# A change to a kernel

A Trainium2 kernel in Tile for eight cores. Each change is traced through the code before it is run; then its result is given, and at the end why.

## The inputs

From the reference program:

~~~python
kernel_name = 'mk_prb_d1_jaxref_r8_d39e0a'
~~~

The reference program's inputs, by name, type and shape, before any split over the cores:

~~~text
L0_attn_x: bfloat16 [4, 1024, 128]
L0_attn_w_qkv: bfloat16 [384, 128]
L0_attn_w_proj: bfloat16 [128, 128]
L0_attn_b_proj: bfloat16 [128]
L0_attn_rpe_q_table: bfloat16 [16, 8, 63]
L0_attn_rpe_k_table: bfloat16 [16, 8, 63]
L0_attn_rpe_v_table: bfloat16 [16, 63, 8]
L0_ffn_gate_w: bfloat16 [64, 128]
L0_ffn_gate_b: bfloat16 [64]
L0_ffn_w1: bfloat16 [64, 88, 128]
L0_ffn_w2: bfloat16 [64, 128, 88]
L0_ffn_w3: bfloat16 [64, 88, 128]
L0_ffn_ws1: bfloat16 [176, 128]
L0_ffn_ws2: bfloat16 [128, 176]
L0_ffn_ws3: bfloat16 [176, 128]
~~~

## The kernel

This version passes the check below. Parts that the changes do not touch are left out, as marked.

~~~python
import numpy as np
import concourse.bass as bass
import concourse.tile as tile
from concourse import mybir
BF = mybir.dt.bfloat16
F32 = mybir.dt.float32
I32 = mybir.dt.int32
U32 = mybir.dt.uint32
ACTF = mybir.ActivationFunctionType
ALU = mybir.AluOpType
AX = mybir.AxisListType
SCALE = 8 ** -0.5
# ... lines 13 to 36 left out
def kernel(tc, ins, outs):
    nc = tc.nc
    V, S, G, T, Y = nc.vector, nc.scalar, nc.gpsimd, nc.tensor, nc.sync
# ... lines 40 to 43 left out
    def mm(o, l, r, start=False):
        T.matmul(o, lhsT=l, rhs=r, start=start, stop=True, skip_group_check=True)
# ... lines 46 to 48 left out
    def flat(t):
        return t[:].rearrange("p a b -> p (a b)")
# ... lines 51 to 58 left out
    ):
        def bank(shape=(128, 512), name="bk"):
            return PM.tile(list(shape), F32, name=name, tag="m")
        xt = C.tile([128, 8, 128], BF, name="xt")
        Y.dma_start(out=xt[:, 0:4], in_=x[bass.ds(pid * 512, 512), :].rearrange("(p t) c -> p t c", t=4))
        S.dma_start(out=xt[:, 4:8], in_=x[bass.ds((pid // 2) * 1024 + (1 - half) * 512, 512), :].rearrange("(p t) c -> p t c", t=4))
        wqkv = C.tile([128, 3, 128], BF, name="wqkv")
        Y.dma_start(out=wqkv[:], in_=ins["L0_attn_w_qkv"][:, :].rearrange("(a p) c -> p a c", p=128))
        rk_in = C.tile([128, 63], BF, name="rk_in")
        S.dma_start(out=rk_in[:], in_=ins["L0_attn_rpe_k_table"][:, :, :].rearrange("h d m -> (h d) m"))
# ... lines 69 to 78 left out
        gb = C.tile([128, 64], BF, name="gb")
# ... lines 80 to 85 left out
        w1_in = C.tile([88, 8, 128], BF, name="w1_in")
        w3_in = C.tile([88, 8, 128], BF, name="w3_in")
        w2_in = C.tile([128, 8, 88], BF, name="w2_in")
        def late_loads():
# ... lines 90 to 97 left out
        def iota(shape, pattern, base, cm, name, dt=F32):
            t_ = C.tile(shape, dt, name=name)
            G.iota(t_[:], pattern, base=base, channel_multiplier=cm, allow_small_or_imprecise_dtypes=True)
            return t_
# ... lines 102 to 110 left out
        def dummies(n):
            pw = bank()
            for _ in range(n):
                mm(pw[:], warm[:, 0:128], warm[:], start=True)
        iopi = iota([128, 1], [[0, 1]], 0, 1, "iopi", I32)
        iop = iota([128, 1], [[0, 1]], 0, 1, "iop")
        iof = iota([128, 128], [[1, 128]], 0, 0, "iof")
        odd_tab = iota([128, 8], [[0, 4], [1, 2]], 0, 0, "odd_tab")
        pid_tab = iota([128, 8], [[1, 8]], 0, 0, "pid_tab")
        rtab = C.tile([128, 5, 32], F32, name="rtab")
        G.memset(rtab[:], 0.0)
        G.memset(rtab[:, 0, 10:13], 1.0)
        G.memset(rtab[:, 1:4:2, 0:8], 1.0)
        G.memset(rtab[:, 1, 10:11], 1.0)
        G.memset(rtab[:, 2, 8:9], 1.0)
        G.memset(rtab[:, 3, 11:12], 1.0)
        G.memset(rtab[:, 4, 9:10], 1.0)
# ... lines 128 to 134 stand in the diff
        zero(tk_p)
        G.memset(vvs[:, 0:4].rearrange("p a b c -> p (a b c)").bitcast(F32), ones2)
        G.memset(vvs[:, 8:11].rearrange("p a b c -> p (a b c)").bitcast(F32), ones2)
        kds = [C.tile([128, 4, 34, 32], BF, name=f"kd{i}") for i in range(2)]
        qds = [C.tile([128, 4, 512], BF, name=f"qd{i}") for i in range(2)]
        zero(kds[0])
        pv = PB.tile([16, 320, 8], BF, name="pv", tag="big", bufs=1)
        G.memset(pv[:].rearrange("h u d -> h (u d)").bitcast(U32), 0)
# ... lines 143 to 149 stand in the diff
                zero(arr[nm], V)
            onesr = C.tile([1, 128], BF, name="onesr")
            V.memset(onesr[:], 1.0)
            ones16 = C.tile([16, 1], BF, name="ones16")
# ... lines 154 to 157 left out
            V.tensor_scalar(natp[:], iop[:], -2.0, 127.0, op0=ALU.mult, op1=ALU.add)
            V.tensor_scalar(odd[:, 1:2], odd[:, 0:1], -1.0, 1.0, op0=ALU.mult, op1=ALU.add)
            is_odd, is_even = odd[:, 0:1], odd[:, 1:2]
            V.scalar_tensor_tensor(natp[:], natp[:], is_odd, iop[:], op0=ALU.mult, op1=ALU.add)
            pint = C.tile([128, 4], I32, name="pint")
            for j, (op_, val) in enumerate(((ALU.bitwise_and, 31), (ALU.arith_shift_right, 3), (ALU.bitwise_and, 7), (ALU.bitwise_and, 63))):
                V.tensor_scalar(pint[:, j:j + 1], iopi[:], val, None, op0=op_)
            perm = C.tile([128, 128], BF, name="perm")
            V.tensor_scalar(perm[:], iof[:], natp[:], None, op0=ALU.is_equal)
            pf = C.tile([128, 4], F32, name="pf")
            V.tensor_copy(pf[:], pint[:])
            r31, pdiv8, pmod8, pmod64 = (pf[:, j:j + 1] for j in range(4))
            ident = C.tile([128, 128], BF, name="ident")
            V.tensor_scalar(ident[:], iof[:], iop[:], None, op0=ALU.is_equal)
# ... lines 172 to 178 stand in the diff
                        fill.pop(0)()
                yi = C.tile([128, n], I32, name=name + "_yi")
                V.tensor_scalar(yi[:], va.bitcast(I32), 1, None, op0=ALU.logical_shift_right)
                other()
# ... lines 183 to 200 stand in the diff
                    V.bn_stats(st[:, t], src[t])
                for t in range(n):
# ... lines 203 to 209 stand in the diff
            def eff1(nm, src):
                blend[nm] = C.tile([128, 63], F32, name=nm + "_t")
                V.tensor_scalar(blend[nm][:], src[:], is_even, None, op0=ALU.mult)
            def eff2(nm, src, dst):
                V.scalar_tensor_tensor(dst[:], src[:, ::-1], is_odd, blend[nm][:], op0=ALU.mult, op1=ALU.add)
            def arow(nm, row, tab, m):
                V.tensor_scalar(arr[nm][:, :, row], hm[:], tab[:, m:m + 1], SCALE, op0=ALU.mult, op1=ALU.mult)
            oh32 = C.tile([128, 32], F32, name="oh32")
            rtmp = C.tile([128, 5, 32], F32, name="rtmp")
            rowi = C.tile([128, 5], F32, name="rowi")
            fill = [
# ... lines 221 to 231 stand in the diff
            for t in (4, 5, 6):
# ... lines 233 to 277 stand in the diff
        q8 = C.tile([128, 512], BF, name="q8", tag="sE")
        tq_d = D.tile([8, 16, 320], BF, name="tq_d")
        tk_d = D.tile([8, 16, 288], BF, name="tk_d")
        mask16 = C.tile([128, 512], BF, name="mask16")
        sel = C.tile([128, 32], BF, name="sel")
        def near_k():
            p_ = bank()
            mm(p_[:], wT[:, 1], xnT[:, 0:512], start=True)
            V.tensor_copy(k8[:, 0:512], p_[:])
            p_ = bank()
            mm(p_[:], wT[:, 1], xnT[:, 512:1024], start=True)
            S.copy(k8[:, 512:1024], p_[:])
            Y.dma_start(out=k8_d[:].rearrange("d h n -> h d n"), in_=k8[:, 0:544])
        def near_q():
# ... lines 292 to 295 left out
        def near_tables():
# ... lines 297 to 308 left out
        def expand(g, masks=True):
            krep = PB.tile([128, 4, 544], BF, name="krep", bufs=1)
            qrep = PB.tile([128, 4, 512], BF, name="qrep", bufs=1)
            tqs[g] = PB.tile([128, 4, 320], BF, name="tqx", bufs=2)
            tks[g] = PB.tile([128, 4, 288], BF, name="tkx", bufs=2)
            for dst, d_, n, step in ((krep, k8_d, 544, 0), (qrep, q8_d, 512, 0), (tks[g], tk_d, 288, 1), (tqs[g], tq_d, 320, 1)):
                a = d_[:]
                m = 4 * n - 16 * step
                src = bass.AP(a.tensor, a.offset + 4 * g * n, [[step, 16], [16 * n, 8], [1, m]])
                Y.dma_start(out=flat(dst)[:, 0:m], in_=src)
            E["krep", g], E["qrep", g] = krep, qrep
        def mask_k(g):
            kd, krep = kds[g % 2], E["krep", g]
            V.tensor_tensor(kd[:, :, :, 0:16], krep[:].rearrange("p h (b l) -> p h b l", l=16), mask16[:, 0:16].unsqueeze(1).unsqueeze(1).to_broadcast([128, 4, 34, 16]), op=ALU.mult)
        def mask_q(g):
            qd, qrep = qds[g % 2], E["qrep", g]
            V.tensor_tensor(qd[:], qrep[:], mask16[:].unsqueeze(1).to_broadcast([128, 4, 512]), op=ALU.mult)
        rvt = C.tile([1, 2, 128], F32, name="rvt")
        rvrow = C.tile([1, 2, 128], BF, name="rvrow")
        def value_rows():
            V.tensor_scalar(rvt[:], rvn[:, ::-1], is_even[:1], None, op0=ALU.mult)
            V.scalar_tensor_tensor(rvrow[:], rvn[:], is_odd[:1], rvt[:], op0=ALU.mult, op1=ALU.add)
        def values(side, J0, n):
            p_ = bank((128, 4, 128))
            for k_ in range(n):
                J = J0 + k_
                mm(p_[:, k_], xnT[:, J * 128:J * 128 + 128], wT[:, 2], start=(k_ == 0))
                mm(p_[:, k_], onesr[:], rvrow[:, side])
            i = VIDX[(side, J0)]
# ... lines 338 to 346 stand in the diff
            G.tensor_tensor(pv[:, 287:317], rv[:, 1:31], rv[:, 0:1].to_broadcast([16, 30, 8]), op=ALU.subtract)
            Y.dma_start(out=pv_d[:], in_=pv[:])
            for i in range(2):
                zero(bts[i])
            zero(kds[1])
        def load_tv(g):
            a = pv_d[:]
            tvs[g] = PB.tile([128, 4, 190, 8], BF, name="tvx", bufs=2)
            src = bass.AP(a.tensor, a.offset + 4 * g * 320 * 8, [[8, 128], [320 * 8, 4], [1, 190 * 8]])
            Y.dma_start(out=tvs[g][:].rearrange("p h u d -> p h (u d)"), in_=src)
        pidf = C.tile([128, 1], F32, name="pidf")
# ... lines 358 to 370 stand in the diff
        def scores(items, ps):
            uns = [units_of_bank(b) for b, h in items]
            for n in range(4):
                for k_, (b, h) in enumerate(items):
                    if n < len(uns[k_]):
                        J, it, nit, col, side = uns[k_][n]
                        g, r = h // 4, 32 * (h % 4)
                        mm(ps[:, k_, col:col + 128 * nit], kA[g][r:r + 32, J * 128:J * 128 + 128], qA[g][r:r + 32, side, it * 128:(it + nit) * 128], start=(n == 0))
        def op(grp, n, o, l, r, start=False):
            return (grp, max(n, 60), lambda: mm(o, l, r, start=start))
        def near_ops(b, h, ps):
# ... lines 382 to 384 left out
            hh = h % 4
            p4 = ps.rearrange("p (j c) -> p j c", c=128)
            qh = qds[(h // 4) % 2][:, hh].rearrange("p (t c l) -> p t c l", c=8, l=16)
            ops = []
# ... lines 389 to 414 left out
        def value_ops(b, h, pr, av, started):
            ops = []
# ... lines 417 to 421 left out
        def table_ops(h, P, te):
            t4 = te[:].rearrange("p (t c) -> p t c", c=128)
            P0, P1, P2 = (p_.rearrange("p (j c) -> p j c", c=128) for p_ in P)
            ops = []
            def part(cb, lo, t0, nt, src, first=False):
                for grp in range(4):
                    l = tvs[h // 4][:, h % 4, lo + 4 * grp:lo + 4 * grp + 4, :].rearrange("p u d -> p (u d)")
                    ops.append(op(grp, 16 * nt, t4[32 * grp:32 * grp + 32, t0:t0 + nt, 16 * cb:16 * cb + 16], l, src[:, 0:nt, 16 * cb:16 * cb + 16], start=first))
            for cb in range(8):
                part(cb, 112 - 16 * cb, 0, 4, P0, cb == 0)
            for cb in (6, 7):
                part(cb, 240 - 16 * cb, 0, 4, P1)
            for cb in (0, 1):
                part(cb, 174 - 16 * cb, 1, 3, P2)
            return ops
        def run_ops(ops):
            queues = [[o for o in ops if o[0] == grp] for grp in range(4)]
            at, t_ = [0] * 4, [0] * 4
            while True:
                live = [grp for grp in range(4) if at[grp] < len(queues[grp])]
                if not live:
                    break
                grp = min(live, key=lambda k_: (t_[k_], k_))
                _, cost, call = queues[grp][at[grp]]
# ... lines 446 to 451 stand in the diff
            a3 = at[:].rearrange("p (n r) -> p n r", r=32)
            rec = W.tile([128, 16], F32, name="rec", bufs=2)
            V.reciprocal(rec[:], a3[:, :, 8])
            bt = bts[g % 2]
            V.tensor_tensor(bt[:, :, 0:8], a3[:, :, 0:8], rec[:].unsqueeze(2).to_broadcast([128, 16, 8]), op=ALU.mult)
            V.transpose(oT[g][:, 0], flat(bt))
# ... lines 458 to 469 stand in the diff
                if pos < len(items):
                    big = SIZES[step % len(SIZES)]
                    chunk = items[pos:pos + big]
                    n = len(chunk)
                    pos += n
                    ps = PS.tile([128, big, 512], F32, name=f"s{big}", tag=f"s{big}", bufs=1)
                    scores(chunk, ps)
                    for k_, (b, h) in enumerate(chunk):
                        ops += near_ops(b, h, ps[:, k_])
                    near_n = len(ops)
# ... lines 480 to 486 stand in the diff
                    fresh = chunk
                for due, h, tm in [e for e in sels if e[0] <= step]:
                    g, r = h // 4, 32 * (h % 4)
                    ops.append(op(h % 4, 512, avs[g][r:r + 32, :], sel[:], tm[:]))
                    tables[g] -= 1
                sels = [e for e in sels if e[0] > step]
                count = 0
                masks = []
                while ready and count < 5:
                    b, h = ready[0]
                    g = h // 4
                    if g not in avs:
                        if any(k_ not in done_groups for k_ in avs):
                            break
                        avs[g] = PAV.tile([128, 512], F32, name="av")
                    ready.pop(0)
                    count += 1
                    left[g] -= 1
                    ops += value_ops(b, h, prob[(b, h)], avs[g], started)
# ... lines 506 to 515 stand in the diff
                    sels.append((step + 2, h, tm))
                for g in groups:
                    if g in avs and g not in done_groups and left[g] == 0 and tables[g] == 0:
                        finish_group(g, avs[g])
                        done_groups.append(g)
                todo.append(fresh)
                if len(todo) >= (2 if step > 3 else 9):
                    while len(todo) > 1:
                        ready += todo.pop(0)
# ... lines 525 to 533 stand in the diff
        cum_d = D.tile([8, 8, 512], BF, name="cum_d")
        def softmax64(pl, n, name):
            mx = C.tile([128, n], F32, name=name + "_mx")
            V.tensor_reduce(mx[:], pl, axis=AX.X, op=ALU.max)
            sc = C.tile([128, n, 64], F32, name=name + "_sc", tag="sI")
            V.tensor_tensor(sc[:], pl, mx[:].unsqueeze(2).to_broadcast([128, n, 64]), op=ALU.subtract)
            S.activation(sc[:], sc[:], ACTF.Exp)
            sm = C.tile([128, n], F32, name=name + "_sm")
            V.tensor_reduce(sm[:], sc[:], axis=AX.X, op=ALU.add)
            V.reciprocal(sm[:], sm[:])
            return sc, sm
        def gate1b():
            p_ = bank()
            mm(p_[:, 0:64], gw_in[:], ident[:64, :64], start=True)
            V.tensor_copy(gwT[:], p_[:, 0:64])
            pg = bank((128, 4, 128))
            for t in range(4):
                mm(pg[:, t], E["xn32", t][:], ident32[:], start=(t == 0))
            V.tensor_copy(gx[:].rearrange("p (q t) -> p q t", t=4), pg[:].rearrange("p t q -> p q t"))
            G.tensor_copy(gxb[:], gx[:])
        def gate2a():
            pl = bank((128, 4, 64))
            for t in range(4):
                mm(pl[:, t], gx[:, t * 128:t * 128 + 128], gwT[:], start=(t == 0))
            sc, sm = softmax64(pl[:], 4, "gate")
# ... lines 559 to 568 stand in the diff
            pc = bank((64, 4, 128))
            for t in range(4):
                mm(pc[:, t], msel[:, t], upper[:], start=(t == 0))
            cum = C.tile([64, 512], BF, name="cum", tag="sE")
            V.tensor_copy(cum[:], flat(pc))
            with tc.collective(replica_groups=GROUPS, shared_outs=[cum_d[:]], sems=1) as cc:
                (recv,) = cc.sems
                cc.remote_dma_broadcast_einops(cum_d[:], cum[:], remote_sem=recv, rearrange="R (S e) f -> S e R f")
                cc.wait_inc(recv, 16, acquire=[cum_d[:]])
        w1T = C.tile([128, 8, 88], BF, name="w1T")
        w3T = C.tile([128, 8, 88], BF, name="w3T")
        s1T = C.tile([128, 2, 88], BF, name="s1T")
        s3T = C.tile([128, 2, 88], BF, name="s3T")
        s2T = C.tile([88, 2, 128], BF, name="s2T")
        def weights_up(src, dst, e0):
# ... lines 584 to 590 stand in the diff
            w2T = E["w2T"]
# ... lines 592 to 635 stand in the diff
            for t in range(4):
                mm(pz[:, t], onesr[:], bp_in[:], start=(t == 0))
                for a in range(2):
                    mm(pz[:, t], hs[a][:, t::4], s2T[:, a])
            V.tensor_tensor(acc[:], pz[:], xt[:, 0:4], op=ALU.add)
        flag = C.tile([1, 1], I32, name="flag")
        m4 = C.tile([16, 5], F32, name="m4")
        def bound(part):
            if part == 0:
                E["hmb"] = C.tile([128, 16], BF, name="hmb")
                V.tensor_copy(E["hmb"][:], hm[:])
                E["sq"] = []
                for j, (src, lo_, n, sc_) in enumerate(((q8, 0, 512, 1.0), (k8, 0, 512, 1.0), (k8, 512, 512, 1.0), (rk, 0, 63, 1.0), (rq, 0, 63, SCALE))):
                    sq = C.tile([128, n], BF, name=f"sq{j}")
                    G.tensor_tensor(sq[:], src[:, lo_:lo_ + n], src[:, lo_:lo_ + n], op=ALU.mult)
                    E["sq"].append(sq)
            if part == 1:
                for j in range(5):
                    p_ = bank()
                    n = 63 if j > 2 else 512
                    mm(p_[:16, 0:n], E["hmb"][:], E["sq"][j][:], start=True)
                    V.tensor_reduce(m4[:, j:j + 1], p_[:16, 0:n], axis=AX.X, op=ALU.max)
            if part == 2:
                b_ = C.tile([16, 4], F32, name="b_")
                V.tensor_tensor(b_[:, 0:1], m4[:, 1:2], m4[:, 2:3], op=ALU.max)
                V.tensor_tensor(b_[:, 1:2], b_[:, 0:1], m4[:, 3:4], op=ALU.add)
                V.tensor_tensor(b_[:, 1:2], b_[:, 1:2], m4[:, 0:1], op=ALU.mult)
                V.scalar_tensor_tensor(b_[:, 0:1], b_[:, 0:1], SCALE * SCALE, m4[:, 4:5], op0=ALU.mult, op1=ALU.mult)
                V.tensor_tensor(b_[:, 0:1], b_[:, 0:1], b_[:, 1:2], op=ALU.add)
                okb = C.tile([16, 1], BF, name="okb")
                V.tensor_scalar(okb[:], b_[:, 0:1], SAFE, None, op0=ALU.is_le)
                p_ = bank()
                mm(p_[:1, 0:1], okb[:], ones16[:], start=True)
                V.tensor_scalar(flag[:], p_[:1, 0:1], -1.0, 16.0, op0=ALU.mult, op1=ALU.add)
# ... lines 670 to 687 left out
        def slots2():
# ... lines 689 to 693 left out
            for k_ in range(4):
                mm(pre[:, k_], esel[:, k_ % 2], cw[:, k_ // 2], start=(k_ == 0))
# ... lines 696 to 698 left out
            V.tensor_reduce(ntile[:], full_t[:], axis=AX.X, op=ALU.add)
            V.tensor_tensor(full_t[:], full_t[:], pre[:], op=ALU.mult)
            rank = C.tile([128, 4], F32, name="rank")
            V.tensor_reduce(rank[:], full_t[:], axis=AX.X, op=ALU.max)
            V.tensor_scalar(rank[:], rank[:], -1.0, pmod64, op0=ALU.mult, op1=ALU.add)
            rowf = C.tile([128, 4], F32, name="rowf")
            V.tensor_scalar(rowf[:], ntile[:], 31.0, None, op0=ALU.min)
# ... lines 706 to 712 stand in the diff
        def slots3():
            ntile, rank, gr = E["ntile"], E["rank"], E["gr"]
            tin_f = C.tile([128, 4], F32, name="tin_f")
            junk = C.tile([128, 128], BF, name="junk")
            for k_ in range(4):
                V.tensor_scalar(junk[:], gr[:, k_], rank[:, k_:k_ + 1], 0.0, op0=ALU.is_le, op1=ALU.add, accum_out=tin_f[:, k_:k_ + 1])
            tok = C.tile([128, 4], F32, name="tok")
            V.scalar_tensor_tensor(tok[:], ntile[:], 128.0, tin_f[:], op0=ALU.mult, op1=ALU.add)
            toku = C.tile([128, 4], U32, name="toku")
# ... lines 722 to 735 stand in the diff
        def expert1b():
            xeT = C.tile([128, 512], BF, name="xeT")
            pe = bank((128, 4, 128))
            for k_ in range(4):
                mm(pe[:, k_], E["xn"][k_][:], ident[:], start=(k_ == 0))
            V.tensor_copy(xeT[:], flat(pe))
            E["xeT"] = xeT
        def expert2():
            xeT, e_of = E["xeT"], E["e_of"]
            gwTb = C.tile([128, 64], BF, name="gwTb")
            V.tensor_copy(gwTb[:], gwT[:])
            pl2 = bank((128, 4, 64))
            for k_ in range(4):
                mm(pl2[:, k_], xeT[:, k_ * 128:k_ * 128 + 128], gwTb[:], start=(k_ == 0))
            sc2, sm2 = softmax64(pl2[:], 4, "eg")
            eg = C.tile([128, 4], F32, name="eg")
            V.scalar_tensor_tensor(eg[:], pidf[:].to_broadcast([128, 4]), 8.0, e_of[:], op0=ALU.mult, op1=ALU.add)
            wsl = C.tile([128, 4], F32, name="wsl")
            for k_ in range(4):
                oh = W.tile([128, 64], F32, name="oh")
                V.scalar_tensor_tensor(oh[:], iof[:, :64], eg[:, k_:k_ + 1], sc2[:, k_], op0=ALU.is_equal, op1=ALU.mult)
# ... lines 757 to 772 stand in the diff
                mm(py[r:r + 64, e // 2], he[:, 64 * e:64 * e + 64], E["w2T"][:, e], start=(e < 2))
            pay = C.tile([128, 4, 132], BF, name="pay")
            zero(pay)
            for k_ in range(4):
                V.tensor_scalar(pay[:, k_, 0:128], py[:, k_], wsl[:, k_:k_ + 1], None, op0=ALU.mult)
            V.tensor_copy(pay[:, :, 128], E["ntile"][:])
            V.tensor_copy(pay[:, :, 129], E["tin_f"][:])
            with tc.collective(replica_groups=GROUPS, shared_outs=[ally[:]], sems=1) as cc:
                (recv,) = cc.sems
                cc.remote_dma_broadcast_einops(ally[:], flat(pay), remote_sem=recv, repeat="R p f -> S p R f")
                cc.wait_inc(recv, 16, acquire=[ally[:]])
        al4 = ally[:].rearrange("p r (k f) -> p (r k) f", f=132)
        def combine1():
            rel = C.tile([128, 32], F32, name="rel")
            V.scalar_tensor_tensor(rel[:], al4[:, :, 128], 128.0, al4[:, :, 129], op0=ALU.mult, op1=ALU.add)
            offs = C.tile([128, 1], F32, name="offs")
            V.tensor_scalar(offs[:], pidf[:], -512.0, -256.0, op0=ALU.mult, op1=ALU.add)
            V.tensor_scalar(rel[:], rel[:], offs[:], None, op0=ALU.add)
            E["rel"] = rel
            E["pm"] = bank()
# ... lines 793 to 799 stand in the diff
            V.tensor_copy(E["yT"][:], E["pm"][:])
        lo = half * 512
        def project_out(po, gs, first):
            for g in gs:
                of = oT[g][:].rearrange("p a n -> p (a n)")
                for t in range(4):
                    mm(po[:, t], of[:, bass.ds(lo + t, 128, step=4)], wpP[:, g], start=(first and g == gs[0] and t == 0))
        def early_out():
            E["base"] = base = C.tile([128, 4, 128], F32, name="base", tag="sD")
            po = bank((128, 4, 128))
            for t in range(4):
                mm(po[:, t], E["yT"][:, t::4], ident[:], start=(t == 0))
# ... lines 812 to 837 stand in the diff
            26: [weights_out2, lambda: weights_up(w3_in, w3T, 4)],
            27: [expert1a, lambda: expand(3)],
            28: [lambda: weights_down(0)],
# ... lines 841 to 850 stand in the diff
            44: [lambda: combine2(12)],
            45: [lambda: combine2(16)],
            46: [lambda: combine2(20)],
# ... lines 854 to 858 left out
        with tc.manual_schedule(engines=ORDERED):
            attend([0, 1, 2, 3], orders, hooks)
        po = bank((128, 4, 128))
        project_out(po, (3,), True)
        fin = C.tile([128, 512], BF, name="fin")
        V.tensor_tensor(fin[:], flat(E["base"]), flat(po), op=ALU.add)
        every = PB.tile([128, 8, 512], BF, name="every", tag="big", bufs=1)
        with tc.collective(replica_groups=GROUPS, shared_outs=[every[:]], sems=1) as cc:
            (recv,) = cc.sems
            cc.remote_dma_broadcast_einops(every[:], fin[:], remote_sem=recv, repeat="R p f -> S p R f")
            cc.wait_inc(recv, 16, acquire=[every[:]])
        o_ap = out[:, :, :]
        dst = bass.AP(o_ap.tensor, 0, [[512, 128], [65536, 8], [1, 512]])
        Y.dma_start(out=dst, in_=every[:])
~~~

## The check

Each version is built for the chip and then run in the instruction-level simulator with its race detector on. The run must end, and the outputs must be finite and agree with the reference within bounds. A version can fail by a data race, a semaphore race, a deadlock, NaN or inf, wrong values, a read of memory that it has not written, or a refusal by the build. The simulator fills memory that was never written with NaN and refuses most reads of bytes that still belong to an earlier tile. Tile gives a tile its slot at its first write; tiles of one tag take their slots in the order in which the code first writes them, while other ready work may be reordered; a deadlock over slots is found when the kernel is built.

## Change 1, to the kernel above

~~~diff
--- before.py
+++ after.py
@@ -128,7 +128,8 @@
         vvs = C.tile([128, 11, 16, 32], BF, name="vv")
         ones2 = float(np.array([0x3F803F80], np.uint32).view(np.float32)[0])
         G.memset(vvs[:, 4:8].rearrange("p a b c -> p (a b c)").bitcast(F32), ones2)
-        io16 = iota([128, 512], [[0, 32], [1, 16]], 0, 0, "io16", BF)
+        io16 = C.tile([128, 512], BF, name="io16", tag="sN")
+        G.iota(io16[:], [[0, 32], [1, 16]], base=0, channel_multiplier=0, allow_small_or_imprecise_dtypes=True)
         tq_p = C.tile([128, 320], BF, name="tq_p")
         tk_p = C.tile([128, 288], BF, name="tk_p")
         zero(tq_p)
@@ -143,7 +144,7 @@
         bts = [C.tile([128, 16, 32], BF, name=f"bt{i}") for i in range(2)]
         kA, qA, tqs, tks, tvs, E = {}, {}, {}, {}, {}, {}
         arr, wA = {}, {}
-        ORDERED = {mybir.EngineType.PE, mybir.EngineType.DVE, mybir.EngineType.Activation, mybir.EngineType.SP}
+        ORDERED = {mybir.EngineType.PE, mybir.EngineType.DVE, mybir.EngineType.Activation, mybir.EngineType.SP, mybir.EngineType.Pool}
         with tc.manual_schedule(engines=ORDERED):
             for nm in ("k", "q"):
                 arr[nm] = C.tile([128, 16, 32], BF, name="arr_" + nm, tag={"k": "sG", "q": "sH"}[nm])
@@ -172,7 +173,7 @@
             hm = C.tile([128, 16], F32, name="hm")
             V.tensor_scalar(hm[:], iof[:, :16], pdiv8, None, op0=ALU.is_equal)
             V.tensor_scalar(arr["k"][:, :, 0:8], iof[:].rearrange("p (h d) -> p h d", d=8), iop[:], None, op0=ALU.is_equal)
-            def rsqrt(va, n, name, fill=()):
+            def rsqrt(va, n, name, fill=(), steps=3):
                 fill = list(fill)
                 def other():
                     if fill:
@@ -183,18 +184,22 @@
                 y = C.tile([128, n], F32, name=name + "_y")
                 V.tensor_scalar(y[:].bitcast(I32), yi[:], -1, 0x5F3759DF, op0=ALU.mult, op1=ALU.add)
                 other()
-                t_ = C.tile([128, n], F32, name=name + "_t")
-                for _ in range(3):
-                    V.scalar_tensor_tensor(t_[:], y[:], -0.5, y[:], op0=ALU.mult, op1=ALU.mult)
-                    other()
-                    V.tensor_tensor(t_[:], t_[:], va, op=ALU.mult)
-                    other()
-                    V.scalar_tensor_tensor(y[:], t_[:], 1.5, y[:], op0=ALU.add, op1=ALU.mult)
-                    other()
+                for k_ in range(steps):
+                    y = newton(y, va, n, f"{name}{k_}", other)
                 while fill:
                     other()
                 return y
-            def norm(src, n, name, fill=()):
+            def newton(y, va, n, name, other=lambda: None):
+                t_ = C.tile([128, n], F32, name=name + "_t")
+                V.scalar_tensor_tensor(t_[:], y[:], -0.5, y[:], op0=ALU.mult, op1=ALU.mult)
+                other()
+                V.tensor_tensor(t_[:], t_[:], va, op=ALU.mult)
+                other()
+                y2 = C.tile([128, n], F32, name=name + "_y")
+                V.scalar_tensor_tensor(y2[:], t_[:], 1.5, y[:], op0=ALU.add, op1=ALU.mult)
+                other()
+                return y2
+            def norm(src, n, name, fill=(), steps=3):
                 st = C.tile([128, n, 6], F32, name=name + "_st")
                 mv = C.tile([128, n, 2], F32, name=name + "_mv")
                 for t in range(n):
@@ -203,7 +208,7 @@
                     V.bn_aggr(mv[:, t], st[:, t])
                 va = C.tile([128, n], F32, name=name + "_va")
                 V.tensor_scalar(va[:], mv[:, :, 1], EPS, None, op0=ALU.add)
-                return mv, rsqrt(va[:], n, name, fill)
+                return mv, va, rsqrt(va[:], n, name, fill, steps)
             rk = C.tile([128, 63], F32, name="rk")
             rq = C.tile([128, 63], F32, name="rq")
             blend = {}
@@ -221,11 +226,19 @@
                 lambda: V.tensor_scalar(arr["q"][:, :, 0:8], iof[:].rearrange("p (h d) -> p h d", d=8), iop[:], SCALE, op0=ALU.is_equal, op1=ALU.mult),
                 lambda: eff1("rq", rq_in), lambda: eff1("rk", rk_in), lambda: eff2("rq", rq_in, rq), lambda: eff2("rk", rk_in, rk),
                 lambda: arow("k", 8, rq, 0), lambda: arow("k", 9, rq, 62), lambda: arow("q", 10, rk, 62), lambda: arow("q", 11, rk, 0),
-                lambda: V.tensor_scalar(oh32[:], iof[:, :32], r31, None, op0=ALU.is_equal),
-                lambda: V.tensor_tensor(rtmp[:], rtab[:], oh32[:].unsqueeze(1).to_broadcast([128, 5, 32]), op=ALU.mult),
             ]
-            dummies(16)
-            mv, rs = norm([xt[:, t] for t in range(8)], 8, "ln", fill)
+            V.tensor_scalar(oh32[:], iof[:, :32], r31, None, op0=ALU.is_equal)
+            V.tensor_tensor(rtmp[:], rtab[:], oh32[:].unsqueeze(1).to_broadcast([128, 5, 32]), op=ALU.mult)
+            V.tensor_reduce(rowi[:], rtmp[:], axis=AX.X, op=ALU.add)
+            kon, qm0, qc0, qm1, qc1 = (rowi[:, j:j + 1] for j in range(5))
+            dummies(9)
+            wT = C.tile([128, 3, 128], BF, name="wT")
+            pT = bank((128, 4, 128))
+            for i in range(3):
+                mm(pT[:, i], wqkv[:, i], ident[:], start=(i == 0))
+            S.copy(wT[:], pT[:, 0:3])
+            dummies(12)
+            mv, va, rs = norm([xt[:, t] for t in range(8)], 8, "ln", fill, 2)
             nmr = C.tile([128, 8], F32, name="nmr")
             V.scalar_tensor_tensor(nmr[:], mv[:, :, 0], -1.0, rs[:], op0=ALU.mult, op1=ALU.mult)
             xnb = C.tile([128, 1024], BF, name="xnb", tag="sA")
@@ -233,45 +246,46 @@
                 S.activation(xnb[:, t * 128:t * 128 + 128], xt[:, t], ACTF.Identity, scale=rs[:, t:t + 1], bias=nmr[:, t:t + 1])
             for t in (7, 0, 1, 2, 3):
                 V.tensor_scalar(xnb[:, t * 128:t * 128 + 128], xt[:, t], mv[:, t, 0:1], rs[:, t:t + 1], op0=ALU.subtract, op1=ALU.mult)
-            V.tensor_reduce(rowi[:], rtmp[:], axis=AX.X, op=ALU.add)
-            kon, qm0, qc0, qm1, qc1 = (rowi[:, j:j + 1] for j in range(5))
-            dummies(8)
-            pA = {}
-            for nm, i in (("k", 1), ("q", 0)):
-                wA[nm] = C.tile([128, 512], BF, name="wA_" + nm)
-                pA[nm] = bank()
-                mm(pA[nm][:], wqkv[:, i], flat(arr[nm]), start=True)
-                S.copy(wA[nm][:, 0:128], pA[nm][:, 0:128])
-                V.tensor_copy(wA[nm][:, 128:512], pA[nm][:, 128:512])
+            pA = bank((128, 2, 128))
+            for j, (nm, i) in enumerate((("k", 1), ("q", 0))):
+                mm(pA[:, j], wqkv[:, i], flat(arr[nm])[:, 0:128], start=(j == 0))
+            wA0 = C.tile([128, 2, 128], BF, name="wA0")
+            S.copy(wA0[:], pA[:])
+            def wslice(nm, g):
+                return wA0[:, {"k": 0, "q": 1}[nm]] if g == 0 else wA[nm][:, g * 128 - 128:g * 128]
+            def weights_qk(nm):
+                i = {"k": 1, "q": 0}[nm]
+                wA[nm] = C.tile([128, 384], BF, name="wA_" + nm)
+                p_ = bank()
+                mm(p_[:, 0:384], wqkv[:, i], flat(arr[nm])[:, 128:512], start=True)
+                V.tensor_copy(wA[nm][:], p_[:, 0:384])
             xnT = C.tile([128, 1024], BF, name="xnT")
+            px = PS.tile([128, 2, 512], F32, name="px", tag="s2", bufs=1)
+            dummies(2)
             for hf in (1, 0):
-                pt_ = bank((128, 4, 128))
+                pt_ = px[:, hf].rearrange("p (t q) -> p t q", t=4)
                 for t in range(4):
                     slot = (half * (3 - 2 * t) + (t + 4 * hf)) * 128
                     mm(pt_[:, t], xnb[:, bass.ds(slot, 128)], perm[:], start=(t == 0))
-                (S.copy if hf else V.tensor_copy)(xnT[:, hf * 512:hf * 512 + 512].rearrange("p (q t) -> p q t", t=4), pt_[:].rearrange("p t q -> p q t"))
-            def project(g, *halves):
-                if halves[0]:
+                (S.copy if hf else V.tensor_copy)(xnT[:, hf * 512:hf * 512 + 512].rearrange("p (q t) -> p q t", t=4), pt_.rearrange("p t q -> p q t"))
+            def project(g, hf):
+                if hf:
                     kA[g] = PB.tile([128, 1024], BF, name="kA", bufs=2)
                     qA[g] = PB.tile([128, 2, 512], BF, name="qA", bufs=2)
-                for hf in halves:
+                p_ = bank()
+                mm(p_[:], wslice("k", g), xnT[:, hf * 512:hf * 512 + 512], start=True)
+                S.activation(kA[g][:, hf * 512:hf * 512 + 512], p_[:], ACTF.Identity, bias=kon)
+                if hf:
                     p_ = bank()
-                    mm(p_[:], wA["k"][:, g * 128:g * 128 + 128], xnT[:, hf * 512:hf * 512 + 512], start=True)
-                    S.activation(kA[g][:, hf * 512:hf * 512 + 512], p_[:], ACTF.Identity, bias=kon)
-                    if hf:
-                        p_ = bank()
-                        mm(p_[:], wA["q"][:, g * 128:g * 128 + 128], xnT[:, 0:512], start=True)
-                        V.tensor_scalar(qA[g][:, 0], p_[:], qm0, qc0, op0=ALU.mult, op1=ALU.add)
-                        V.tensor_scalar(qA[g][:, 1, 128:512], p_[:, 128:512], qm1, qc1, op0=ALU.mult, op1=ALU.add)
+                    mm(p_[:], wslice("q", g), xnT[:, 0:512], start=True)
+                    V.tensor_scalar(qA[g][:, 0], p_[:], qm0, qc0, op0=ALU.mult, op1=ALU.add)
+                    V.tensor_scalar(qA[g][:, 1, 128:512], p_[:, 128:512], qm1, qc1, op0=ALU.mult, op1=ALU.add)
+            dummies(2)
+            project(0, 1)
+            rs = newton(rs, va[:], 8, "ln2")
             for t in range(4):
                 E["xn32", t] = C.tile([128, 128], F32, name=f"xn32_{t}", tag=f"sx{t}")
                 G.tensor_scalar(E["xn32", t][:], xt[:, t], mv[:, t, 0:1], rs[:, t:t + 1], op0=ALU.subtract, op1=ALU.mult)
-            project(0, 1, 0)
-            wT = C.tile([128, 3, 128], BF, name="wT")
-            pT = bank((128, 4, 128))
-            for i in range(3):
-                mm(pT[:, i], wqkv[:, i], ident[:], start=(i == 0))
-            S.copy(wT[:], pT[:, 0:3])
         k8_d = D.tile([8, 16, 544], BF, name="k8_d")
         q8_d = D.tile([8, 16, 512], BF, name="q8_d")
         k8 = C.tile([128, 1024], BF, name="k8", tag="sD")
@@ -338,9 +352,9 @@
             V.tensor_copy(vvs[:, i:i + n, :, 0:8], p_[:, 0:n].rearrange("p n (h d) -> p n h d", d=8))
         pv_d = D.tile([16, 320, 8], BF, name="pv_d")
         def value_tables():
-            rv_t = C.tile([16, 63, 8], F32, name="rv_t")
+            rv_t = C.tile([16, 63, 8], F32, name="rv_t", tag="sL")
             V.tensor_scalar(rv_t[:], rv_in[:], is_even[:16], None, op0=ALU.mult)
-            rv = C.tile([16, 63, 8], F32, name="rv")
+            rv = C.tile([16, 63, 8], F32, name="rv", tag="sM")
             V.scalar_tensor_tensor(rv[:], rv_in[:, ::-1, :], is_odd[:16], rv_t[:], op0=ALU.mult, op1=ALU.add)
             G.tensor_tensor(pv[:, 97:158], rv[:, 1:62], rv[:, 62:63].to_broadcast([16, 61, 8]), op=ALU.subtract)
             G.tensor_tensor(pv[:, 0:97], rv[:, 0:1].to_broadcast([16, 97, 8]), rv[:, 62:63].to_broadcast([16, 97, 8]), op=ALU.subtract)
@@ -358,13 +372,13 @@
         ident32 = C.tile([128, 128], F32, name="ident32")
         upper = C.tile([128, 128], BF, name="upper")
         asel = C.tile([128, 4, 128], BF, name="asel")
-        iob = C.tile([128, 512], BF, name="iob")
         def late_constants():
             V.tensor_copy(pidf[:], pid_tab[:, bass.ds(pid, 1)])
             V.tensor_scalar(ident32[:], iof[:], iop[:], None, op0=ALU.is_equal)
             V.tensor_scalar(upper[:], iof[:], iop[:], None, op0=ALU.is_ge)
             zero(asel)
             V.tensor_scalar(asel[:].rearrange("p g (h r) -> p (g h) r", r=32)[:, :, 0:8], iof[:].rearrange("p (h d) -> p h d", d=8), iop[:], None, op0=ALU.is_equal)
+            E["iob"] = iob = C.tile([128, 512], BF, name="iob", tag="sN")
             G.iota(iob[:], [[1, 512]], base=-256, channel_multiplier=0, allow_small_or_imprecise_dtypes=True)
         wpP = C.tile([128, 4, 128], BF, name="wpP")
         oT = [C.tile([128, 2, 512], BF, name=f"oT{g}") for g in range(4)]
@@ -446,6 +460,7 @@
                 call()
                 at[grp] += 1
                 t_[grp] += cost
+            return max(t_)
         def finish_group(g, av):
             at = W.tile([128, 512], F32, name="at", bufs=1)
             V.transpose(at[:], av[:])
@@ -458,12 +473,12 @@
             V.tensor_copy(oT[g][:, 1], oT[g][:, 0, ::-1])
         SIZES = [3, 2]
         def attend(groups, orders, hooks):
-            items = [(orders[g][hh][k_], 4 * g + hh) for g in groups for k_ in range(8) for hh in range(4)]
+            items = [(b, 4 * g + hh) for g in groups for b, hh in orders[g]]
             left = {g: 32 for g in groups}
             tables = {g: 4 for g in groups}
             pos, step = 0, 0
             prob, avs, near, started = {}, {}, {}, set()
-            ready, todo, sels, done_groups = [], [], [], []
+            ready, todo, sels, done_groups, sums = [], [], [], [], []
             while len(done_groups) < len(groups):
                 ops = []
                 fresh = []
@@ -480,7 +495,7 @@
                     if near_n:
                         run_ops(ops)
                         ops = []
-                    pr = PB.tile([128, 3, 512], BF, name="pr", bufs=8)
+                    pr = PB.tile([128, 3, 512], BF, name="pr", bufs=9)
                     S.activation(pr[:, 0:n], ps[:, 0:n], ACTF.Exp)
                     for k_, it in enumerate(chunk):
                         prob[it] = pr[:, k_]
@@ -506,10 +521,15 @@
                     if b < 3:
                         near[(b, h)] = prob[(b, h)]
                         if all((bb, h) in near for bb in range(3)):
-                            te = bank(name="te")
-                            ops += table_ops(h, [near[(bb, h)] for bb in range(3)], te)
-                            masks.append((h, te))
-                run_ops(ops)
+                            sums.append(h)
+                for h in sums[:2]:
+                    te = bank(name="te")
+                    ops += table_ops(h, [near[(bb, h)] for bb in range(3)], te)
+                    masks.append((h, te))
+                sums = sums[2:]
+                spent = run_ops(ops)
+                if step < 8:
+                    dummies(2)
                 for h, te in masks:
                     tm = W.tile([128, 512], BF, name="tm", bufs=3)
                     V.tensor_tensor(tm[:], te[:], mask16[:], op=ALU.mult)
@@ -525,9 +545,11 @@
                 for f in hooks.get(step, ()):
                     f()
                 step += 1
-        FAR = [5, 6, 7, 4, 3, 0, 1, 2]
+        FAR = [(b, hh) for b in (5, 6, 7, 4, 3) for hh in range(4)]
+        FAR += [(0, 0), (0, 1), (1, 0), (0, 2), (1, 1), (2, 0), (0, 3), (1, 2), (2, 1), (1, 3), (2, 2), (2, 3)]
         STAG = [[0, 1, 2, 5, 6, 7, 3, 4], [5, 0, 1, 2, 6, 7, 3, 4], [5, 6, 7, 0, 1, 2, 3, 4], [5, 6, 7, 3, 0, 1, 2, 4]]
-        orders = [[FAR] * 4, STAG, STAG, STAG]
+        MIX = [(STAG[hh][k_], hh) for k_ in range(8) for hh in range(4)]
+        orders = [FAR, MIX, MIX, MIX]
         gx = C.tile([128, 512], F32, name="gx", tag="sF")
         gxb = C.tile([128, 512], BF, name="gxb", tag="sK")
         gwT = C.tile([128, 64], F32, name="gwT")
@@ -559,10 +581,11 @@
             mt = C.tile([128, 4, 64], F32, name="mt")
             top = C.tile([128, 4, 8], F32, name="top")
             msel = C.tile([128, 4, 64], BF, name="msel")
+            V.tensor_tensor(mt[:], sc[:], sm[:].unsqueeze(2).to_broadcast([128, 4, 64]), op=ALU.mult)
+            V.tensor_tensor(mt[:], mt[:], gb[:].unsqueeze(1).to_broadcast([128, 4, 64]), op=ALU.add)
             for t in range(4):
-                V.scalar_tensor_tensor(mt[:, t], sc[:, t], sm[:, t:t + 1], gb[:], op0=ALU.mult, op1=ALU.add)
                 V.max(top[:, t], mt[:, t])
-                V.tensor_scalar(msel[:, t], mt[:, t], top[:, t, 5:6], None, op0=ALU.is_ge)
+            V.tensor_tensor(msel[:], mt[:], top[:, :, 5:6].to_broadcast([128, 4, 64]), op=ALU.is_ge)
             E["msel"] = msel
         def gate2b():
             msel = E["msel"]
@@ -584,7 +607,7 @@
             p_ = bank((128, 4, 88))
             for e in range(4):
                 mm(p_[:, e], src[:, e0 + e], ident[:88, :88], start=(e == 0))
-            V.tensor_copy(dst[:, e0:e0 + 4], p_[:])
+            S.copy(dst[:, e0:e0 + 4], p_[:])
         def weights_down(e0):
             if e0 == 0:
                 E["w2T"] = C.tile([88, 8, 128], BF, name="w2T", tag="sA")
@@ -592,44 +615,43 @@
             p_ = bank((88, 4, 128))
             for e in range(4):
                 mm(p_[:, e], w2_in[:, e0 + e], ident[:], start=(e == 0))
-            V.tensor_copy(w2T[:, e0:e0 + 4], p_[:])
+            S.copy(w2T[:, e0:e0 + 4], p_[:])
         def weights_shared():
             p_ = bank((128, 4, 88))
             for a in range(2):
                 mm(p_[:, a], ws1_in[:, a], ident[:88, :88], start=(a == 0))
                 mm(p_[:, 2 + a], ws3_in[:, a], ident[:88, :88])
-            V.tensor_copy(s1T[:], p_[:, 0:2])
-            V.tensor_copy(s3T[:], p_[:, 2:4])
+            S.copy(s1T[:], p_[:, 0:2])
+            S.copy(s3T[:], p_[:, 2:4])
             p_ = bank((88, 4, 128))
             for a in range(2):
                 mm(p_[:, a], ws2_in[:, a * 88:a * 88 + 88], ident[:], start=(a == 0))
-            V.tensor_copy(s2T[:], p_[:, 0:2])
+            S.copy(s2T[:], p_[:, 0:2])
         def weights_out():
             wpT = C.tile([128, 128], BF, name="wpT")
             p_ = bank((128, 4, 128))
             mm(p_[:, 0], wp_in[:], ident[:], start=True)
-            V.tensor_copy(wpT[:], p_[:, 0])
+            S.copy(wpT[:], p_[:, 0])
             E["wpT"] = wpT
         def weights_out2():
             wpT = E["wpT"]
             p_ = bank((128, 4, 128))
             for g in range(4):
                 mm(p_[:, g], asel[:, g], wpT[:], start=(g == 0))
-            V.tensor_copy(wpP[:], p_[:])
-        def swiglu(p1, p3, name, tag=None):
-            th = W.tile([88, 512], F32, name="th", bufs=1)
-            S.activation(th[:], p1, ACTF.Tanh, scale=0.5)
-            V.scalar_tensor_tensor(th[:], th[:], 1.0, p1, op0=ALU.add, op1=ALU.mult)
-            h_ = C.tile([88, 512], BF, name=name, tag=tag or name)
-            V.scalar_tensor_tensor(h_[:], th[:], 0.5, p3, op0=ALU.mult, op1=ALU.mult)
-            return h_
+            S.copy(wpP[:], p_[:])
+        def swiglu(pp, dst):
+            th = W.tile([88, 256], F32, name="th", bufs=2)
+            S.activation(th[:], pp[:, 0], ACTF.Tanh, scale=0.5)
+            V.scalar_tensor_tensor(th[:], th[:], 1.0, pp[:, 0], op0=ALU.add, op1=ALU.mult)
+            V.scalar_tensor_tensor(dst, th[:], 0.5, pp[:, 1], op0=ALU.mult, op1=ALU.mult)
         hs = {}
-        def shared_up(a):
-            p1 = bank((88, 512))
-            mm(p1[:], s1T[:, a], gxb[:], start=True)
-            p3 = bank((88, 512))
-            mm(p3[:], s3T[:, a], gxb[:], start=True)
-            hs[a] = swiglu(p1[:], p3[:], f"hs{a}", ("sG", "sH")[a])
+        def shared_up(a, c):
+            if c == 0:
+                hs[a] = C.tile([88, 512], BF, name=f"hs{a}", tag=("sG", "sH")[a])
+            pp = bank((88, 2, 256))
+            mm(pp[:, 0], s1T[:, a], gxb[:, c * 256:c * 256 + 256], start=True)
+            mm(pp[:, 1], s3T[:, a], gxb[:, c * 256:c * 256 + 256])
+            swiglu(pp, hs[a][:, c * 256:c * 256 + 256])
         def shared_down():
             E["acc"] = acc = C.tile([128, 4, 128], F32, name="acc", tag="sF")
             pz = bank((128, 4, 128))
@@ -706,7 +728,7 @@
             V.scalar_tensor_tensor(rowf[:], e_of[:], 32.0, rowf[:], op0=ALU.mult, op1=ALU.add)
             rowu = C.tile([128, 4], U32, name="rowu")
             V.tensor_copy(rowu[:], rowf[:])
-            gr = C.tile([128, 4, 128], BF, name="gr")
+            gr = C.tile([128, 4, 128], BF, name="gr", tag="sM")
             for k_ in range(4):
                 G.indirect_dma_start(out=gr[:, k_], out_offset=None, in_=crows, in_offset=bass.IndirectOffsetOnAxis(ap=rowu[:, k_:k_ + 1], axis=0))
             E.update(ntile=ntile, rank=rank, gr=gr)
@@ -722,14 +744,14 @@
             tokc = C.tile([128, 4], F32, name="tokc")
             V.tensor_scalar(tokc[:], tok[:], 4095.0, None, op0=ALU.min)
             V.tensor_copy(toku[:], tokc[:])
-            xe = C.tile([128, 4, 128], BF, name="xe")
+            xe = C.tile([128, 4, 128], BF, name="xe", tag="sL")
             for k_ in range(4):
                 G.indirect_dma_start(out=xe[:, k_], out_offset=None, in_=x, in_offset=bass.IndirectOffsetOnAxis(ap=toku[:, k_:k_ + 1], axis=0))
             E.update(tin_f=tin_f, xe=xe)
         E["ally"] = ally = PB.tile([128, 8, 528], BF, name="ally", tag="big", bufs=1)
         def expert1a():
             xe = E["xe"]
-            emv, ers = norm([xe[:, k_] for k_ in range(4)], 4, "eln")
+            emv, _, ers = norm([xe[:, k_] for k_ in range(4)], 4, "eln")
             E["xn"] = [C.tile([128, 128], BF, name=f"xne{k_}", tag=f"sx{k_}") for k_ in range(4)]
             for k_ in range(4):
                 V.tensor_scalar(E["xn"][k_][:], xe[:, k_], emv[:, k_, 0:1], ers[:, k_:k_ + 1], op0=ALU.subtract, op1=ALU.mult)
@@ -757,16 +779,18 @@
                 V.tensor_reduce(wsl[:, k_:k_ + 1], oh[:], axis=AX.X, op=ALU.add)
             V.tensor_tensor(wsl[:], wsl[:], sm2[:], op=ALU.mult)
             E["wsl"] = wsl
-        def expert3():
+        def expert3(c):
             xeT = E["xeT"]
-            p1 = bank((88, 512))
-            p3 = bank((88, 512))
-            for p_, w_ in ((p1, w1T), (p3, w3T)):
-                for e in range(8):
-                    mm(p_[:, 64 * e:64 * e + 64], w_[:, e], xeT[:, 64 * e:64 * e + 64], start=(e == 0))
-            E["he"] = swiglu(p1[:], p3[:], "he", "sC")
+            if c == 0:
+                E["he"] = C.tile([88, 512], BF, name="he", tag="sC")
+            pp = bank((88, 2, 256))
+            for j, w_ in enumerate((w1T, w3T)):
+                for e in range(4):
+                    n = 4 * c + e
+                    mm(pp[:, j, 64 * e:64 * e + 64], w_[:, n], xeT[:, 64 * n:64 * n + 64], start=(j == 0 and e == 0))
+            swiglu(pp, E["he"][:, c * 256:c * 256 + 256])
         def expert4():
-            he, wsl = E["he"], E["wsl"]
+            he, wsl = E["he"][:], E["wsl"]
             py = bank((128, 4, 128))
             for e in range(8):
                 r = 64 * (e % 2)
@@ -793,7 +817,7 @@
         def combine2(s0):
             for s_ in range(s0, s0 + 4):
                 ohs = W.tile([128, 512], BF, name="ohs", bufs=4)
-                V.tensor_scalar(ohs[:], iob[:], E["rel"][:, s_:s_ + 1], None, op0=ALU.is_equal)
+                V.tensor_scalar(ohs[:], E["iob"][:], E["rel"][:, s_:s_ + 1], None, op0=ALU.is_equal)
                 mm(E["pm"][:], al4[:, s_, 0:128], ohs[:], start=(s_ == 0))
         def combine3():
             E["yT"] = C.tile([128, 512], BF, name="yT", tag="sK")
@@ -812,26 +836,28 @@
             project_out(po, (0, 1, 2), False)
             V.tensor_tensor(base[:], E["acc"][:], po[:], op=ALU.add)
         hooks = {
-            0: [near_k, value_rows],
-            1: [near_q, near_tables, lambda: expand(0)],
-            2: [lambda: values(0, 4, 4), value_tables],
+            0: [near_k, near_q, lambda: project(0, 0), near_tables],
+            1: [value_rows, lambda: expand(0), lambda: values(0, 4, 4)],
+            2: [value_tables],
             3: [lambda: values(0, 0, 4), lambda: load_tv(0), late_constants],
             4: [lambda: values(1, 0, 3), gate1b],
-            5: [late_loads], 8: [lambda: expand(1)],
-            6: [gate2a],
+            5: [late_loads],
+            6: [gate2a, lambda: bound(0)],
             7: [lambda: mask_k(0), lambda: mask_q(0)],
+            8: [lambda: weights_qk("k"), lambda: expand(1)],
             9: [gate2b],
-            10: [lambda: project(1, 1), lambda: load_tv(1)],
-            11: [lambda: project(1, 0), lambda: mask_k(1), lambda: mask_q(1)], 12: [weights_shared],
-            13: [lambda: shared_up(0)],
+            10: [lambda: weights_qk("q"), lambda: load_tv(1)],
+            11: [lambda: project(1, 1), lambda: project(1, 0), lambda: mask_k(1), lambda: mask_q(1)],
+            13: [weights_shared],
             14: [slots1],
-            15: [lambda: shared_up(1)],
+            15: [lambda: shared_up(0, 0)],
             16: [slots2, lambda: expand(2)],
-            17: [shared_down, lambda: bound(0)],
-            18: [lambda: load_tv(2), lambda: bound(1)],
+            17: [lambda: shared_up(0, 1)],
+            18: [lambda: load_tv(2), lambda: bound(1), lambda: shared_up(1, 0)],
+            19: [lambda: shared_up(1, 1)],
             20: [lambda: project(2, 1), lambda: bound(2)],
             21: [slots3, lambda: project(2, 0)],
-            22: [lambda: mask_k(2), lambda: weights_up(w1_in, w1T, 0)],
+            22: [lambda: mask_k(2), lambda: shared_down(), lambda: weights_up(w1_in, w1T, 0)],
             23: [lambda: mask_q(2), lambda: weights_up(w1_in, w1T, 4)],
             24: [weights_out],
             25: [lambda: weights_up(w3_in, w3T, 0)],
@@ -841,10 +867,10 @@
             29: [expert1b, lambda: load_tv(3)],
             30: [lambda: weights_down(4)],
             31: [expert2],
-            32: [expert3],
-            33: [lambda: project(3, 1), lambda: mask_k(3)],
+            32: [lambda: expert3(0)],
+            33: [lambda: project(3, 1), lambda: mask_k(3), lambda: expert3(1)],
             34: [lambda: project(3, 0), lambda: mask_q(3)],
-            35: [expert4],
+            36: [expert4],
             41: [combine1, lambda: combine2(0)],
             42: [lambda: combine2(4)],
             43: [lambda: combine2(8)],
~~~

### Trace

1. The diff in order.
   - `io16` moves to tag "sN".
   - Pool joins `ORDERED`.
   - `rsqrt`/`norm` gain `steps`; `newton` makes fresh tiles.
   - `oh32`, `rtmp`, `rowi` and `wT` move earlier.
   - `wA` splits into `wA0` (g 0) and `weights_qk` (g 1 to 3).
   - The transposes use `px`, tag "s2".
   - `project` takes one half, and `project(0, 0)` becomes a hook.
   - `rv_t`/`xe` share "sL", `rv`/`gr` share "sM", and `iob` takes "sN".
   - `pr` goes to 9 buffers; `sums` caps the tables at two a step; `dummies(2)` runs before step 8.
   - `FAR` becomes a list of pairs.
   - The gate loop is vectorised, and weight evacuations move to ScalarE.
   - `swiglu`, `shared_up` and `expert3` work in 256-column halves.
   - The hooks are re-timed.

2. Does `iob` destroy `io16` too early? `io16` is written before the ordered block. It appears to feed `mask16` in `near_tables` (hook 0, lines left out). `iob` is first written in `late_constants`, hook 3, so the slot passes on after the earlier readers. `combine2` reads `E["iob"]` from step 41. No printed line reads `io16` after step 3.

3. Can Pool in program order close a cycle? The sharp place is `q8`, tag "sE", shared with `cum` of `gate2b` at step 9. `bound(0)` reads `q8` on Pool. At its old hook, 17, an ordered Pool would have read it after VectorE's write of `cum`, which needs the slot. The diff puts `bound(0)` at 6, so all the squares precede `cum`. `k8` ("sD") passes to `base` only in `early_out`. `hmb` and `sq` have their own tags, and parts 1 and 2 stay at 18 and 20. That suspicion closes on `6: [gate2a, lambda: bound(0)]`.

4. Newton. `norm(..., fill, 2)` does trips 0 and 1 with names `ln0`, `ln1`; the later call uses `ln2`, so no name collides. The relative error goes from about 3.4e-2 to 1.8e-3 to 5e-6 after two trips, well below bf16. The third trip feeds only `xn32`, which the gate needs. `eln` runs three. `while fill` empties the list, so both `arr` tiles are whole before `pA`.

5. Weights. `pA` is one bank: j=0 starts at columns 0:128, and j=1 has no start. The Trainium skill's PSUM page says that a start clears the written bits of the whole bank in the quadrants, and that a later matmul without it overwrites clear columns. Hence j=1 is right. For g=1, `wslice` gives `wA[nm][:, 0:128]`, made from `arr` columns 128:256; for g=3 it gives 256:384 from 384:512. `weights_qk` runs at 8 and 10, `project(1, …)` at 11. `arr` tags "sG"/"sH" are next written by `hs[0]` at 15 and `hs[1]` at 18, after those reads.

6. `px`: halves 1 and 0 lie in separate banks, each with its own start at t=0. The copies drain it; the first attend tile with tag "s2" comes at step 1. Nothing in the copies waits on attention.

7. `project(0, 0)` runs in hook 0, after the scores of step 0. Those cover (5,0), (5,1), (5,2). `kA[0][:, 0:512]` is still unwritten then, so does bank 5 touch J below 4? `units_of_bank` is left out. The 4 by 8 block grid has 16 units on the other half, enough for banks 5 to 7, and `FAR` starts with exactly those. The printed lines show no J below 4 there; a residual risk stays. From step 1 all of `kA[0]` is written. `qA[0][:, 0]` and `[:, 1, 128:512]` come from `project(0, 1)` in the prelude.

8. Table timing for group 0. Chunks of 3 and 2 accumulate to 3, 5, 8, 10, 13, 15, 18, 20, 23. At the end of step 4 ten items are ready. Values consumed by the end of steps 5 to 14: 5, 10, 15, 18, 20, 23, 25, 28, 30, 32. Head 0 closes at (2,0), item 26, step 12; head 1 at item 29, step 13; heads 2 and 3 at items 31 and 32, step 14. So `te` counts are 1, 1, 2.
   `tm` has 3 buffers, and a selection runs two steps later. At step 14 the first `tm` is consumed in `run_ops` before the two new ones, so tiles 2, 3, 4 fill exactly three slots. Group 1 must wait for group 0's accumulator, then drains five a step; its heads close at its items 9, 14, 23, 32, one a step. No wait circles back.

9. `pr`: step 8's tile holds (0,0), (0,1), (1,0), last used at 13; nine buffers need it back at 17. Step 9's, with (0,2), is last used at 14 and needed at 18. Item 33, of group 1, sits in step 12's tile and is used from about 17, needed back at 21. These fit. `dummies(2)` ends before any `te` exists.

10. Masks: the first near item, 21, comes at step 8; `mask_k(0)` and `mask_q(0)` are at 7. Group 1 starts with item 33 at step 12; masks are at 11. `expand(0)` at 1 follows `near_q` and `near_tables` at 0. `value_rows` precedes `values(0, 4, 4)` in hook 1, and `wT` exists.

11. Gate: `top[:, :, 5:6].to_broadcast([128, 4, 64])` gives each tile its sixth value, as `top[:, t, 5:6]` did. Multiply then add keeps the fp32 order. All operands are in SBUF.

12. Halves: `pp` (88, 2, 256) fills one 2 KiB bank; only its first matmul starts. Each VectorE instruction takes one PSUM input (`pp[:, 0]` or `pp[:, 1]`) with `th` in SBUF, as the Trainium skill's PSUM page requires. `expert3(1)` covers n = 4 to 7 and columns 256:512 of `he` at 33; `expert4` reads at 36. All four `hs` halves are ready by 19, for `shared_down` at 22. `acc` takes `gx`'s slot "sF" long after the gate read it. ScalarE's copies from PSUM to bf16 SBUF are legal.

13. "sL"/"sM": `rv` is last read by Pool in hook 2; `gr` lands at 16, `xe` at 21. Space: `pr` adds 3072 bytes per partition; `iob`, `gr` and `xe` give back 1024 each. The new Newton tiles add a few hundred bytes. The total is not printed.

14. Weighing: no printed line gives a fault. The riskiest new access is step 0's scores with half of `kA[0]` unwritten, closed as far as the text shows by `FAR` beginning at bank 5. The old-slot read of `q8` is closed by `bound(0)` at 6. The small net growth in space is a minor risk. The forecast is a pass.

Verdict before the run: it passes the check (chance of passing: 77 in 100).

### Result

The version passed the check.

## Why change 1 passed

A near version deadlocked:

~~~text
concourse.bass_interp.DeadlockException: Deadlock detected!
Tile cum_904 (needed by I-905, InstTensorCopy from kernel.py::596) is waiting for a slot of tag 'sE' of pool 'const' (bufs=1); all of that tag's slots are held by q8_358.
Tile krep_1664 (needed by I-1668, InstDMACopy from kernel.py::332) is waiting for a slot of tag 'krep' (without tag= or offset=, a tile's tag is its name) of pool 'probs' (bufs=1); all of that tag's slots are held by krep_792.
Tile bk_1089 (needed by I-1090, InstMatmult from kernel.py::45) is waiting for a slot of tag 'm' of pool 'ps_m' (bufs=2); all of that tag's slots are held by bk_1033, bk_899.
[cut]
~~~

From that version to this one:

~~~diff
--- before.py
+++ after.py
@@ -843,5 +843,5 @@
             4: [lambda: values(1, 0, 3), gate1b],
             5: [late_loads],
-            6: [gate2a],
+            6: [gate2a, lambda: bound(0)],
             7: [lambda: mask_k(0), lambda: mask_q(0)],
             8: [lambda: weights_qk("k"), lambda: expand(1)],
@@ -853,5 +853,5 @@
             15: [lambda: shared_up(0, 0)],
             16: [slots2, lambda: expand(2)],
-            17: [lambda: shared_up(0, 1), lambda: bound(0)],
+            17: [lambda: shared_up(0, 1)],
             18: [lambda: load_tv(2), lambda: bound(1), lambda: shared_up(1, 0)],
             19: [lambda: shared_up(1, 1)],
~~~

The riskiest place is tag `sE`, which `q8` and `cum` share with one buffer. `cum` is first written in `gate2b`, hook 9, and needs `q8`'s slot, so every reader of `q8` has to come before it. One reader is `G.tensor_tensor(sq[:], src[:, lo_:lo_ + n], ...)` in `bound(0)`.

In the near version `bound(0)` ran in hook 17. There VectorE's write of `cum` waits for a Pool read that the code issues eight steps later. The same change adds `mybir.EngineType.Pool` to `ORDERED`, and VectorE is in that set too, so the read cannot be moved ahead of its place. Before it on Pool stand the gathers of `slots2` (hook 16), whose `rowu` VectorE writes after `cum`, so the wait closes into a cycle. The message names the two tiles: `cum_904` waits for `sE`, held by `q8_358`. The waits of `krep_1664` and `bk_1089` are likely the queues backed up behind it.

In this version `6: [gate2a, lambda: bound(0)]` puts the squares before hook 9, so the slot is free when `cum` asks for it. The kernel before the change also had `bound(0)` at 17 and built. There Pool was outside `ORDERED`, so its reads could be scheduled ahead. The check's text states that a slot is given at first write; that `q8` holds it until its last reader is read from the message.

On a chip. No chip run of this version is shown, and a pass in the simulator leaves that open.

The trace in hindsight. The forecast was right. Step 3 decided it: it named `q8`, `cum`, the old hook 17 and the new hook 6. One sentence of step 8 is false, without effect on the result: `STAG[3]` has bank 2 at index 6, so group 1's last head closes at its item 28, not 32, and five a step is only the cap, reached in the group's first two steps (17 and 18) before it follows the scores at three or two. The recounts of group 0 in step 8 (items 26, 29, 31 and 32; steps 12, 13, 14 and 14) and of step 9 (the step 8 tile back at 17, the step 12 tile at 21) hold. Step 7 rested on the left-out `units_of_bank`, step 2 on the left-out body of `near_tables`, and step 13 on an unprinted space total; the pass settles these for the build and the simulator only.

To carry over. When an engine joins the set kept in program order, check each one-buffer tag shared by two tiles: a reader of the earlier tile on that engine that the code issues after the first write of the later one closes a cycle if work ahead of it on that engine waits, as here, for that write or for work kept in order behind it.
